# A change to a kernel

A Trainium2 kernel in raw Bass. Each change is traced through the code before it is run; then its result is given, and at the end why.

## The reference

~~~python
import numpy as np
import jax
import jax.numpy as jnp
def _softmax(x, axis=-1):
    return jax.nn.softmax(x, axis=axis)
def _gelu(x):
    return jax.nn.gelu(x, approximate=True)
def _silu(x):
    return jax.nn.silu(x)
def _sigmoid(x):
    return jax.nn.sigmoid(x)
def _layernorm(x, axis=-1, eps=1e-05):
    m = jnp.mean(x, axis=axis, keepdims=True)
    v = jnp.var(x, axis=axis, keepdims=True)
    return (x - m) / jnp.sqrt(v + eps)
def _scatter_add(tgt, idx, src, axis=0):
    return tgt.at[idx].add(src)
def _segment_sum(src, seg, n):
    return jax.ops.segment_sum(src, seg, n)
kernel_name = 'mk_gnn_ffn_d1_gnn_r8_130099'
def setup_inputs(seed: int=0):
    np.random.seed(seed)
    _w = jnp.asarray
    def _rec_inputs():
        import jax
        import jax.numpy as jnp
        _gk = jax.random.key(seed)
        x = -0.0006008 + 1.001 * jax.random.normal(jax.random.fold_in(_gk, 1), (6250, 256), jnp.float32)
        _s = jax.random.randint(jax.random.fold_in(_gk, 2), (50000,), 0, 6250, jnp.int32)
        _d = jax.random.randint(jax.random.fold_in(_gk, 3), (50000,), 0, 6250, jnp.int32)
        _loop = jnp.arange(6250, dtype=jnp.int32)
        src = jnp.concatenate([_s, _d, _loop])
        dst = jnp.concatenate([_d, _s, _loop])
        _o = jnp.argsort(dst, stable=True)
        src = src[_o]
        dst = dst[_o]
        return (x, src, dst)
    x, src, dst = _rec_inputs()
    def _L0_gnn_setup():
        import jax, jax.numpy as jnp
        import numpy as np
        N_NODES = 1250
        N_EDGES = 20000
        D = 256
        P = 2.0
        key = jax.random.key(seed)
        k1, k2, k3, k4 = jax.random.split(key, 4)
        X = jax.random.normal(k1, (N_NODES, D), dtype=jnp.float32)
        edge_index = jax.random.randint(k2, (2, N_EDGES), 0, N_NODES, dtype=jnp.int64)
        scale = 1.0 / np.sqrt(D)
        W_root = jax.random.normal(k3, (D, D), dtype=jnp.float32) * scale
        W_neigh = jax.random.normal(k4, (D, D), dtype=jnp.float32) * scale
        b = jnp.zeros((D,), dtype=jnp.float32)
        return {'X': X, 'edge_index': edge_index, 'W_root': W_root, 'W_neigh': W_neigh, 'b': b}
    _L0_gnn_all = _L0_gnn_setup()
    _L0_gnn_in = {k: v for k, v in _L0_gnn_all.items() if k in ('W_root', 'W_neigh', 'b')}
    del _L0_gnn_all
    def _L0_ffn_setup():
        import jax, jax.numpy as jnp
        import numpy as np
        E, D, H, TOP_K = (6, 256, 256, 2)
        ROUTER_H = D // 2
        key = jax.random.key(seed)
        ks = jax.random.split(key, 12)
        s = 1.0 / np.sqrt(D)
        sh = 1.0 / np.sqrt(H)
        sr = 1.0 / np.sqrt(ROUTER_H)
        return {'features': jax.random.normal(ks[0], (8, 512, D), dtype=jnp.float32), 'router_w1': jax.random.uniform(ks[1], (D, ROUTER_H), jnp.float32, -s, s), 'router_b1': jnp.zeros((ROUTER_H,), jnp.float32), 'router_w2': jax.random.uniform(ks[2], (ROUTER_H, E), jnp.float32, -sr, sr), 'router_b2': jnp.zeros((E,), jnp.float32), 'expert_w1': jax.random.uniform(ks[3], (E, D, H), jnp.float32, -s, s), 'expert_b1': jnp.zeros((E, H), jnp.float32), 'expert_w2': jax.random.uniform(ks[4], (E, H, H), jnp.float32, -sh, sh), 'expert_b2': jnp.zeros((E, H), jnp.float32), 'expert_w3': jax.random.uniform(ks[5], (E, H, D), jnp.float32, -sh, sh), 'expert_b3': jnp.zeros((E, D), jnp.float32)}
    _L0_ffn_all = _L0_ffn_setup()
    _L0_ffn_in = {k: v for k, v in _L0_ffn_all.items() if k in ('router_w1', 'router_b1', 'router_w2', 'router_b2', 'expert_w1', 'expert_b1', 'expert_w2', 'expert_b2', 'expert_w3', 'expert_b3')}
    del _L0_ffn_all
    return {'x': x, 'src': src, 'dst': dst, 'L0_gnn_W_root': _L0_gnn_in['W_root'], 'L0_gnn_W_neigh': _L0_gnn_in['W_neigh'], 'L0_gnn_b': _L0_gnn_in['b'], 'L0_ffn_router_w1': _L0_ffn_in['router_w1'], 'L0_ffn_router_b1': _L0_ffn_in['router_b1'], 'L0_ffn_router_w2': _L0_ffn_in['router_w2'], 'L0_ffn_router_b2': _L0_ffn_in['router_b2'], 'L0_ffn_expert_w1': _L0_ffn_in['expert_w1'], 'L0_ffn_expert_b1': _L0_ffn_in['expert_b1'], 'L0_ffn_expert_w2': _L0_ffn_in['expert_w2'], 'L0_ffn_expert_b2': _L0_ffn_in['expert_b2'], 'L0_ffn_expert_w3': _L0_ffn_in['expert_w3'], 'L0_ffn_expert_b3': _L0_ffn_in['expert_b3']}
def reference(x, src, dst, L0_gnn_W_root, L0_gnn_W_neigh, L0_gnn_b, L0_ffn_router_w1, L0_ffn_router_b1, L0_ffn_router_w2, L0_ffn_router_b2, L0_ffn_expert_w1, L0_ffn_expert_b1, L0_ffn_expert_w2, L0_ffn_expert_b2, L0_ffn_expert_w3, L0_ffn_expert_b3):
    import jax
    import jax.numpy as jnp
    def _L0_gnn_ref(X, edge_index, W_root, W_neigh, b):
        import jax, jax.numpy as jnp
        import numpy as np
        N_NODES = 1250
        N_EDGES = 20000
        D = 256
        P = 2.0
        n = X.shape[0]
        row, col = (edge_index[0], edge_index[1])
        ones = jnp.ones((row.shape[0],), dtype=X.dtype)
        deg = jax.ops.segment_sum(ones, row, num_segments=n)
        denom = jnp.maximum(deg, 1.0)[:, None]
        neigh_sum = jax.ops.segment_sum(X[col], row, num_segments=n)
        neigh_mean = neigh_sum / denom
        H = jax.nn.relu(X @ W_root + neigh_mean @ W_neigh + b)
        diffs = jnp.abs(H[row] - H[col]) ** P
        gg = jax.ops.segment_sum(diffs, row, num_segments=n) / denom
        return jnp.tanh(gg)
    def _L0_ffn_ref(features, router_w1, router_b1, router_w2, router_b2, expert_w1, expert_b1, expert_w2, expert_b2, expert_w3, expert_b3):
        import jax, jax.numpy as jnp
        import numpy as np
        E, D, H, TOP_K = (6, 256, 256, 2)
        ROUTER_H = D // 2
        rh = jax.nn.relu(features @ router_w1 + router_b1)
        expert_logits = jax.nn.softmax(rh @ router_w2 + router_b2, axis=-1)
        top_w, top_i = jax.lax.top_k(expert_logits, TOP_K)
        routing_weights = jax.nn.softmax(top_w, axis=-1)
        h1 = jax.nn.relu(jnp.einsum('bsd,edh->bseh', features, expert_w1) + expert_b1)
        h2 = jax.nn.relu(jnp.einsum('bseh,ehf->bsef', h1, expert_w2) + expert_b2)
        expert_out = jnp.einsum('bsef,efo->bseo', h2, expert_w3) + expert_b3
        sel = jnp.take_along_axis(expert_out, top_i[:, :, :, None], axis=2)
        combined = jnp.sum(sel * routing_weights[..., None], axis=2)
        return combined
    edge_index = jnp.stack([src, dst])
    x = x + _L0_gnn_ref(_layernorm(x, axis=-1), edge_index, L0_gnn_W_root, L0_gnn_W_neigh, L0_gnn_b)
    x = x + _L0_ffn_ref(_layernorm(x, axis=-1)[None], L0_ffn_router_w1, L0_ffn_router_b1, L0_ffn_router_w2, L0_ffn_router_b2, L0_ffn_expert_w1, L0_ffn_expert_b1, L0_ffn_expert_w2, L0_ffn_expert_b2, L0_ffn_expert_w3, L0_ffn_expert_b3)[0]
    return x
_drawn_inputs = setup_inputs
def setup_inputs(seed=0):
    import zlib
    import numpy as np
    out = dict(_drawn_inputs(seed))
    spreads = {'L0_gnn_b': (0.0, 0.1),
     'L0_ffn_router_b1': (0.0, 0.1),
     'L0_ffn_router_b2': (0.0, 0.1),
     'L0_ffn_expert_b1': (0.0, 0.767),
     'L0_ffn_expert_b2': (0.0, 0.325),
     'L0_ffn_expert_b3': (0.0, 0.1)}
    factors = {}
    for name, (base, spread) in spreads.items():
        noise = np.random.default_rng([zlib.crc32(name.encode()), seed]).standard_normal(out[name].shape)
        drawn = base * np.exp(spread * noise) if base else spread * noise
        out[name] = jnp.asarray(drawn.astype(out[name].dtype))
    for name, factor in factors.items():
        out[name] = (out[name] * factor).astype(out[name].dtype)
    return out
~~~

## The kernel

This version passes the check below. Parts that the changes do not touch are left out, as marked.

~~~python
from contextlib import ExitStack
import concourse.bass as bass
from concourse import mybir
F32 = mybir.dt.float32
F16 = mybir.dt.float16
I32 = mybir.dt.int32
U32 = mybir.dt.uint32
ALU = mybir.AluOpType
ACT = mybir.ActivationFunctionType
AX_X = mybir.AxisListType.X
P = 128
EPS = 1e-5
SQUARES = 6
HOTS = 6
BANKS = 4
LAG = 3
TOP_PAD = 8
GROUP = 4
# ... lines 19 to 24 left out
class Queue:
    def __init__(self, lane):
        self.steps, self.lane, self.seen = [], lane, {}
    def put(self, issue, after=(), lane=None, by=1):
        waits = []
        for other, value in after:
            if self.seen.get(id(other), 0) < value:
                self.seen[id(other)] = value
                waits.append((other.sem, value))
        lane = lane or self.lane
        self.steps.append((waits, issue, lane.sem, by))
        return lane.add(by)
    def dma(self, lane, out, in_, after=()):
        return self.put(lambda e: e.dma_start(out, in_), after, lane, 16)
    def prepare(self, issue, after=()):
        self.steps.append(([(other.sem, value) for other, value in after], issue, None, 0))
    def wait(self, event):
        self.steps.append(([(event[0].sem, event[1])], None, None, 0))
# ... lines 43 to 50 left out
def gnn_moe_kernel(nc, x, src, dst, w_root, w_neigh, b_gnn, rw1, rb1, rw2, rb2,
                   ew1, eb1, ew2, eb2, ew3, eb3, out):
    N, D = x.shape
    E = src.shape[0]
    NE, _, HID = ew1.shape
    RH = rw1.shape[1]
    KD = D // P
    KH = HID // P
    NB = -(-N // P)
# ... lines 60 to 69 left out
    NT = ((E + C * NB * (R8 - 1)) // R8 + NB * (RT - 1)) // RT
# ... lines 71 to 77 left out
    with ExitStack() as ctx:
# ... lines 79 to 83 left out
        h_table = nc.dram_tensor("h_table", [NB * P, D], F32, kind="Internal").ap()
# ... lines 85 to 101 left out
        free = node[:, :, :].rearrange("p b d -> p (b d)")
# ... lines 103 to 117 left out
        upto, count, nrow, cum, row0, base, before, move = (take_cb() for _ in range(8))
# ... lines 119 to 124 left out
        ident = sb("ident", [P, P])
        below = sb("below", [P, P])
        ones = sb("ones", [P, P])
# ... lines 128 to 138 left out
        stats = sb("stats", [P, NB, 6])
        mv = sb("mv", [P, NB, 2])
        rstd = sb("rstd", [P, NB])
# ... lines 142 to 148 left out
        ps = [ctx.enter_context(nc.psum_tensor(f"ps{i}", [P, 512], F32)) for i in range(8)]
# ... lines 150 to 218 left out
        v_shift, v_picks, v_term, t_place = {}, {}, {}, {}
# ... lines 220 to 283 left out
        at = 0
# ... lines 285 to 360 left out
        def layer_norm_steps(stat_events, b0=0, n=NB):
            var, root, quot = (nsc[:, i, b0:b0 + n] for i in range(3))
            v0 = dve.put(lambda e: e.tensor_scalar(var, mv[:, b0:b0 + n, 1], EPS, None, ALU.add), after=stat_events)
            a0 = act.put(lambda e: e.activation(root, var, ACT.Sqrt), after=[v0])
            yield a0
            v1 = dve.put(lambda e: e.reciprocal(quot, root), after=[a0])
            v1 = dve.put(lambda e: e.tensor_tensor(quot, quot, var, ALU.mult), after=[v1])
            v1 = dve.put(lambda e: e.tensor_tensor(root, root, quot, ALU.add), after=[v1])
            v1 = dve.put(lambda e: e.tensor_scalar(root, root, 0.5, None, ALU.mult), after=[v1])
            yield dve.put(lambda e: e.reciprocal(rstd[:, b0:b0 + n], root), after=[v1])
        stat = [dve.put(lambda e, b=b: e.bn_stats(stats[:, b, :], node[:, b, :]), after=[got_x]) for b in range(NB)]
        v = [dve.put(lambda e, b=b: e.bn_aggr(mv[:, b, :], stats[:, b, :]), after=[stat[b]]) for b in range(NB)]
        _, v_rstd = layer_norm_steps(v)
        l_tab = lane("l_tab")
        CH = 7
        xn_at = {}
        def root_product(b):
            for j in range(KD):
                pe.put(lambda e, b=b, j=j: e.matmul(ps[6 + b % 2][:, 0:D], lhs[:, b % 2, j * P:(j + 1) * P],
                                                    wg[:, j, :], start=(j == 0), stop=False),
                       after=[moved[b], got_wg] + ([r_at[b - 2]] if b >= 2 else []))
            prod[b] = pe.put(lambda e, b=b: e.matmul(ps[6 + b % 2][:, 0:D], ones[0:1, :], bg[:, :],
                                                     start=False, stop=True))
            r_at[b] = act.put(lambda e, b=b: e.activation(node[:, b, :], ps[6 + b % 2][:, 0:D], ACT.Copy),
                              after=[prod[b], xn_written])
        for b in range(NB):
            xn_at[b] = v_xn = dve.put(lambda e, b=b: e.tensor_scalar(node[:, b, :], node[:, b, :], mv[:, b, 0:1], rstd[:, b:b + 1],
                                                          ALU.subtract, ALU.mult), after=[v_rstd])
            if b % CH == CH - 1 or b == NB - 1:
                b0 = b - b % CH
                xn_written = sp.dma(l_tab, xn_table[b0 * P:(b + 1) * P, :].rearrange("(b p) d -> p b d", p=P),
                                    node[:, b0:b + 1, :], after=[v_xn])
        turned, moved, prod, r_at = {}, {}, {}, {}
        def root_block(b):
            if b < NB:
                for j in range(KD):
                    turned[b] = pe.put(lambda e, j=j: e.transpose(ps[4 + b % 2][:, j * P:(j + 1) * P],
                                                                  node[:, b, j * P:(j + 1) * P], ident[:, :]),
                                       after=[xn_at[b], c_id] + ([moved[b - 2]] if b >= 2 else []))
                moved[b] = act.put(lambda e: e.activation(lhs[:, b % 2, 0:D], ps[4 + b % 2][:, 0:D], ACT.Copy),
# ... lines 401 to 404 left out
        whole, rest = divmod(NT, P)
# ... lines 406 to 408 left out
        if rest:
            listed = sp.dma(l_list, loaded_tiles[0:rest, whole, :], tiles_of[whole * P:NT, :])
        per = 512 // P
        for j in range(TJ):
            n = min(P, NT - j * P)
            t_list = pe.put(lambda e, j=j, n=n: e.transpose(
                ps[j // per][:, (j % per) * P:(j % per) * P + n], loaded_tiles[0:n, j, :], ident[0:n, 0:n]),
# ... lines 416 to 426 left out
        def edge_pass(table, table_written, width, first, square, beside=None):
            ready = dve.put(lambda e: e.memset(acc, 0.0), after=first + [scattered])
# ... lines 429 to 436 left out
            def add(k):
                def issue(e):
                    block = acc[:, bass.ds(place_of[k], width)]
                    return e.tensor_tensor(block, ps[k % BANKS][:, 0:width], block, ALU.add)
                added[k] = dve.put(issue, after=[summed[k], added.get(k - 1, ready)])
            for k in range(NT + LAG):
                if LAG <= k:
                    load_offset(k - LAG)
                if k < NT:
                    def free(depth):
# ... lines 447 to 449 left out
                    got[k] = pool.put(lambda e, k=k, row=row: e.indirect_dma_start(
                        out=row, out_offset=None, in_=table,
                        in_offset=bass.IndirectOffsetOnAxis(ap=idx[:, k:k + 1], axis=0)),
                        after=[v_idx, table_written] + free(ring), lane=l_row[slot], by=16)
                    hot_at[k] = dve.put(lambda e, k=k: e.tensor_scalar(
                        hot[:, k % HOTS, :], iota[:, :], local[:, k:k + 1], None, ALU.is_equal),
                        after=[v_local, c_iota] + free(HOTS))
                    need = [got[k], hot_at[k]]
                    moving, total = rows1[:, slot, :], ps[k % BANKS][:, 0:width]
                    if square:
                        squared[k] = act.put(lambda e, row=row, sq=sq: e.activation(rows2[:, sq, :], row, ACT.Square),
                                             after=[got[k]] + free(SQUARES))
                        need.append(squared[k])
                        moving = rows2[:, slot:sq + 1:sq - slot, :]
                        total = total.rearrange("p (a w) -> p a w", a=2)
                    need += [added[k - BANKS]] if k >= BANKS else list(first)
                    summed[k] = pe.put(lambda e, k=k, moving=moving, total=total: e.matmul(
                        total, hot[:, k % HOTS, :], moving, start=True, stop=True), after=need)
# ... lines 468 to 478 left out
        turned, moved, prod, h_at, v_mean, h_written = {}, {}, {}, {}, {}, None
# ... lines 480 to 483 left out
        def neighbour_product(b):
            nonlocal h_written
            for j in range(KD):
                prod[b] = pe.put(lambda e, b=b, j=j: e.matmul(
                    ps[HD + b % HD][:, 0:D], left[:, b % HD, j * P:(j + 1) * P], wg[:, KD + j, :],
                    start=(j == 0), stop=(j == KD - 1)), after=[moved[b]] + ([h_at[b - HD]] if b >= HD else []))
# ... lines 490 to 492 left out
            h_at[b] = act.put(lambda e, b=b: e.activation(node[:, b, :], pre[:, b % HD, :], ACT.Relu),
                              after=[v_pre])
            if b % CH == CH - 1 or b == NB - 1:
                b0 = b - b % CH
                h_written = sp.dma(l_tab, h_table[b0 * P:(b + 1) * P, :].rearrange("(b p) d -> p b d", p=P),
                                   node[:, b0:b + 1, :], after=[h_at[b], xn_written])
        for b in range(NB + 1):
            if b < NB:
                v_mean[b] = dve.put(lambda e, b=b: e.tensor_scalar(
                    mean[:, b % HD, :], by_block[:, b, 0:D], rden[:, b:b + 1], None, ALU.mult),
                    after=[v_rden] + ([turned[b - HD]] if b >= HD else []))
                for j in range(KD):
                    turned[b] = pe.put(lambda e, b=b, j=j: e.transpose(
                        ps[b % HD][:, j * P:(j + 1) * P], mean[:, b % HD, j * P:(j + 1) * P], ident[:, :]),
                        after=[v_mean[b]] + ([moved[b - HD]] if b >= HD else [sums1]))
                moved[b] = act.put(lambda e, b=b: e.activation(left[:, b % HD, :], ps[b % HD][:, 0:D], ACT.Copy),
# ... lines 509 to 511 left out
        sums2 = edge_pass(h_table, h_written, W2, [h_at[NB - 1], prod[NB - 1]], True)
        groups = [range(g, min(g + GROUP, NB)) for g in range(0, NB, GROUP)]
        cut = [0, 5, 10, len(groups)]
        chunks = [range(groups[i][0], groups[j - 1][-1] + 1) for i, j in zip(cut, cut[1:])]
        tiles_in = [(2 * P * len(c) + NE * (P - 1)) // P for c in chunks]
        tile0 = [sum(tiles_in[:s]) for s in range(len(chunks) + 1)]
        XT = tile0[-1]
        CB, CT = max(len(c) for c in chunks), max(tiles_in)
        assert CT <= P
        W12 = KD * HID + KH * HID + 2 * KH
        REC = W12 + KH * D + D
        at = 0
# ... lines 524 to 537 left out
        r1 = carve(KD, RH)
        r2 = carve(NE)
        NBR = 2 * NE * KH + 1
        bias_rows = carve(P)[0:NBR, :]
        row_b2 = carve(NE)[0:1, :]
        bias_cols = carve(NBR)
        br1 = bias_cols[:, 2 * NE * KH:NBR]
        xn = [carve(GROUP, D) for _ in range(2)]
        xnT = [carve(GROUP, KD, P) for _ in range(2)]
        rh = carve(GROUP * P)
        logits = carve(NB, TOP_PAD)
        gate = carve(2, NB)
        y_row = carve(2, NB, dt=U32)
        shift = carve(NB)
        lane_no = carve(1)
        routed = -(-at // W2)
        tok = carve(XT, dt=U32)
        rec_at = carve(XT, dt=I32)
        top, top_i, pick = (carve(CB, TOP_PAD) for _ in range(3))
        scal = carve(6, CB)
        chosen = carve(2, CB)
        picked = carve(2, NE * CB)
        member, total, cumul, place = (carve(NE * CB) for _ in range(4))
        spot, lane_f, tile_f = (carve(2, CB) for _ in range(3))
        spot_i, part_i = (carve(2 * CB, dt=I32) for _ in range(2))
        ex = carve(8, NE)
        ex_i = carve(NE, dt=I32)
        tile_hot = carve(CB * CT).bitcast(F16)
        past = carve(CT, NE - 1)
        sorting = -(-at // W2)
        row_b3 = carve(NE * D)[0:1, :]
        records = carve(NE, REC)
        records_flat = records.rearrange("p a b -> p (a b)")
        loaded = -(-at // W2)
        xT = carve(2, KD * P)
        h1, h2 = carve(KH * P), carve(KH * P)
        YB, YG, XR = 3, 6, 4
        y_out = carve(YB, D)
        y_in = carve(YG, D)
        assert at <= NB * W2
        wbuf = arena[:, 0:2 * W12].rearrange("p (r w) -> p r w", r=2)
        xg = arena[:, 2 * W12:2 * W12 + XR * D].rearrange("p (r d) -> p r d", r=XR)
        lane_hot = arena[:, 4 * 4 * D:4 * 4 * D + CB * P // 2].bitcast(F16).rearrange("p (b m) -> p b m", b=CB)
        assert 4 * 4 * D + CB * P <= SLOTS * W1 + 2 * D and 2 * W12 + XR * D <= 4 * 4 * D
        xn_at, xn_out, turned2, moved2, rh_at, log_ps, log_at, xnT_read = ({} for _ in range(8))
        sorted_at, gate_at, ready = {}, {}, {}
# ... lines 584 to 586 left out
        def load_router():
            clear = [x1_at[routed]]
            sp.dma(l_rw, r1, rw1.rearrange("(k p) n -> p k n", p=P), after=clear)
            sp.dma(l_rw, r2, rw2)
            sp.dma(l_rw, bias_rows[0:NE * KH, :], eb1.rearrange("e (k p) -> (e k) p", p=P))
# ... lines 592 to 600 stand in the diff
        def load_experts():
            clear = [x1_at[loaded]]
            for ex_ in range(NE):
                for at_, a in ((0, ew1), (KD * HID, ew2), (W12, ew3)):
                    sp.dma(l_ew, records[:, ex_, at_:at_ + KH * D].rearrange("p (k n) -> p k n", k=KH),
                           a[ex_].rearrange("(k p) n -> p k n", p=P), after=clear)
            ready["ew"] = sp.dma(l_ew, row_b3, eb3.rearrange("(a e) n -> a (e n)", a=1))
        def spread_biases():
            b3_at = {}
            clear = [x1_at[loaded]]
            for i in range(2):
                a = act.put(lambda e, i=i: e.activation(
                    records[:, :, W12 - 2 * KH + i * KH:W12 - KH + i * KH],
# ... lines 614 to 675 stand in the diff
            b0, n = blocks[0], len(blocks)
            lg = logits[:, b0:b0 + n, :]
            shape = [P, n, TOP_PAD]
            top_u = top_i.bitcast(U32)
            pk = pick[:, 0:n, :]
            s_sum, s_p1, s_p2, s_w1, s_w2, s_d = (scal[:, i, 0:n] for i in range(6))
            v = log_at[blocks[-1] // GROUP]
            was = [sorted_at[s - 1]] if s else [x1_at[sorting]]
            for i in range(n):
                v_t = dve.put(lambda e, i=i: e.max(top[:, i, :], lg[:, i, :]), after=[v] + was)
            yield
            for i in range(n):
                v_t = dve.put(lambda e, i=i: e.max_index(top_u[:, i, :], top[:, i, :], lg[:, i, :]), after=[v_t])
            yield
# ... lines 690 to 694 left out
            yield
            v = dve.put(lambda e: e.tensor_reduce(s_sum, pk[:, :, 0:NE], AX_X, ALU.add), after=[a])
            v = dve.put(lambda e: e.reciprocal(s_p1, s_sum), after=[v])
            v = dve.put(lambda e: e.tensor_tensor(s_p2, s_p2, s_p1, ALU.mult), after=[a2, v])
# ... lines 699 to 702 left out
            by_expert = [P, NE, n]
            is_ = [picked[:, c, 0:NE * n].rearrange("p (a b) -> p a b", a=NE) for c in range(2)]
            mem, tot, cum, plc = (t[:, 0:NE * n].rearrange("p (a b) -> p a b", a=NE)
                                  for t in (member, total, cumul, place))
            for c in range(2):
                v_is = dve.put(lambda e, c=c: e.tensor_tensor(
# ... lines 709 to 724 stand in the diff
            yield
            v = dve.put(lambda e: e.memset(prev[:, 0:1], 0.0), after=[v])
            v = dve.put(lambda e: e.tensor_copy(prev[:, 1:NE], cum[:, 0:NE - 1, n - 1]), after=[v])
            v = dve.put(lambda e: e.tensor_tensor(own, cum[:, :, n - 1], prev, ALU.subtract), after=[v])
            v = dve.put(lambda e: e.tensor_scalar(ex_i, own, float(P - 1), None, ALU.add), after=[v])
            v = dve.put(lambda e: e.tensor_scalar(ex_i, ex_i, 7, None, ALU.logical_shift_right), after=[v])
            v = dve.put(lambda e: e.tensor_copy(tiles, ex_i), after=[v])
            v = dve.put(lambda e: e.tensor_tensor_scan(upto_t, tiles, tiles, 0.0, ALU.add, ALU.bypass), after=[v])
            v = dve.put(lambda e: e.tensor_tensor(first_t, upto_t, tiles, ALU.subtract), after=[v])
            v = dve.put(lambda e: e.scalar_tensor_tensor(off, first_t, float(P), prev, ALU.mult, ALU.subtract),
                        after=[v])
            yield
# ... lines 737 to 743 stand in the diff
            for c in range(2):
                v = dve.put(lambda e, c=c: e.tensor_reduce(spot[:, c, 0:n], is_[c].rearrange("p a b -> p b a"),
                                                           AX_X, ALU.add), after=[v_p])
            spots = spot_i.rearrange("p (c b) -> p c b", c=2)[:, :, 0:n]
            parts = part_i.rearrange("p (c b) -> p c b", c=2)[:, :, 0:n]
            v = dve.put(lambda e: e.tensor_copy(y_row[:, :, b0:b0 + n], spot[:, :, 0:n]), after=[v])
            yield
# ... lines 751 to 753 left out
            v = dve.put(lambda e: e.tensor_scalar(parts, spots, 7, None, ALU.logical_shift_right), after=[v])
            v = dve.put(lambda e: e.tensor_copy(tile_f[:, :, 0:n], parts), after=[v])
            v = dve.put(lambda e: e.tensor_tensor(
                past[:, 0:nt, :], iota[:, 0:nt].unsqueeze(2).to_broadcast([P, nt, NE - 1]),
                upto_t[:, 0:NE - 1].unsqueeze(1).to_broadcast([P, nt, NE - 1]), ALU.is_ge), after=[v])
# ... lines 759 to 765 stand in the diff
            for c in range(2):
                yield
                v = dve.put(lambda e, c=c: e.tensor_tensor(
                    th[:, 1, :, :], iota[:, 0:nt].unsqueeze(1).to_broadcast(wide),
                    tile_f[:, c, 0:n].unsqueeze(2).to_broadcast(wide), ALU.is_equal), after=[v] + hot_read)
                dve.put(lambda e: e.tensor_scalar(th[:, 0, :, :], th[:, 1, :, :], lane_no, None, ALU.mult),
                        after=[v, ready["token"]])
                v = dve.put(lambda e: e.tensor_tensor(
                    th[:, 1, :, :], th[:, 1, :, :], iota[:, b0:b0 + n].unsqueeze(2).to_broadcast(wide), ALU.mult),
                    after=[dve.lane.add(0)])
                yield
                v = dve.put(lambda e, c=c: e.tensor_tensor(
                    lane_hot[:, 0:n, :], iota[:, :].unsqueeze(1).to_broadcast([P, n, P]),
# ... lines 779 to 791 stand in the diff
        l_xr = [lane("l_xr0"), lane("l_xr1")]
        xr = arena[:, 0:2 * XG * D].rearrange("p (h r d) -> p h r d", h=2, r=XG)
        XD = 8
        mid = arena[:, 2 * XG * D:2 * XG * D + XD * D].rearrange("p (r d) -> p r d", d=D)
        x1_at, tanh_at, prod_at, got_xr, stat = {}, {}, {}, {}, {}
        v_half = dve.put(lambda e: e.tensor_scalar(deg[:, :], deg[:, :], 0.5, None, ALU.mult), after=[sums2, v_rden])
        def reload_x(g):
            b, nb = g * XG, min(XG, NB - g * XG)
            full = min(nb, NB - 1 - b)
            free = [x1_at[b - XG - 1]] if g >= 2 else [sums2]
            if full:
                got_xr[g] = sp.dma(l_xr[g % 2], xr[:, g % 2, 0:full, :],
                                   x[b * P:(b + full) * P, :].rearrange("(b p) d -> p b d", p=P), after=free)
            if full < nb:
                zr = pool.put(lambda e: e.memset(xr[:, g % 2, full, :], 0.0), after=free)
                got_xr[g] = sp.dma(l_xr[g % 2], xr[0:LAST, g % 2, full, :], x[(NB - 1) * P:N, :], after=[zr])
        def half_products(b):
            t1 = mid[:, b % XD, :]
            v = dve.put(lambda e: e.scalar_tensor_tensor(t1, node[:, b, :], deg[:, b:b + 1], sq[:, b, 0:D],
                                                         ALU.mult, ALU.subtract),
                        after=[v_half, h_at[NB - 1]] + ([x1_at[b - XD]] if b >= XD else []))
            prod_at[b] = pool.put(lambda e: e.tensor_tensor(t1, t1, node[:, b, :], ALU.mult), after=[v])
        def finish_x1(b):
            t1 = mid[:, b % XD, :]
            v = dve.put(lambda e: e.scalar_tensor_tensor(t1, t1, 2.0, sq[:, b, D:W2], ALU.mult, ALU.add),
                        after=[prod_at[b]])
            tanh_at[b] = act.put(lambda e: e.activation(t1, t1, ACT.Tanh, scale=rden[:, b:b + 1]), after=[v])
        def add_x(b):
            g, i = divmod(b, XG)
            x1_at[b] = pool.put(lambda e: e.tensor_tensor(node[:, b, :], mid[:, b % XD, :], xr[:, g % 2, i, :],
                                                          ALU.add), after=[tanh_at[b], got_xr[g], prod_at[b]])
        def stats_x1(b):
            stat[b] = dve.put(lambda e: e.bn_stats(stats[:, b, :], node[:, b, :]), after=[x1_at[b]])
        routing, sorting_now, started, asked = [], [], 0, False
        def behind(done):
            nonlocal started, asked
            if done >= routed and not asked:
                load_router()
                asked = True
            if sorting_now and next(sorting_now[0], "end") == "end":
                sorting_now.pop(0)
            if done % 2 == 0 and done < NB - 1:
# ... lines 834 to 846 stand in the diff
        SKEW = 2
        for i in range(NB + 3 * SKEW):
            b = i - 2 * SKEW
            if 0 <= b < NB:
                add_x(b)
# ... lines 852 to 854 left out
                    load_experts()
            if i < NB:
                half_products(i)
            if 0 <= i - SKEW < NB:
                finish_x1(i - SKEW)
# ... lines 860 to 868 stand in the diff
        l_y = [lane(f"l_y{i}") for i in range(YB)]
        l_back = [lane(f"l_back{i}") for i in range(YG)]
        l_out = lane("l_out")
        got_x1, turned, moved, copied, t1_at, h1_at, t2_at, h2_at, t3_at, y_at, y_sent = ({} for _ in range(11))
        dve_rec, pe_rec = {}, {}
        chunk_of = [s for s, c in enumerate(tiles_in) for _ in range(c)]
        def record_of(k, engine, kept):
            def issue(e):
                kept[k] = nc.values_load(rec_at[0:1, k:k + 1], engines=[engine], min_val=0, max_val=(NE - 1) * REC,
                                         skip_runtime_bounds_check_because="a tile's expert is below NE")
            return issue
        def fetch(k):
            s = chunk_of[k]
            last = chunks[s][-1] // GROUP
            got_x1[k] = pool.put(lambda e: e.indirect_dma_start(
                out=xg[:, k % XR, :], out_offset=None, in_=xn_table,
                in_offset=bass.IndirectOffsetOnAxis(ap=tok[:, k:k + 1], axis=0)),
                after=[sorted_at[s], xn_out[last], xn_out[last - 1], done1] + ([turned[k - XR]] if k >= XR else []),
                lane=l_x[k % XR], by=16)
# ... lines 888 to 896 stand in the diff
            copied[k] = dve.put(lambda e: e.tensor_copy(wbuf[:, k % 2, :], records_flat[:, bass.ds(dve_rec[k], W12)]),
                                after=[ready["records"], done1] + ([h2_at[k - 2]] if k >= 2 else []))
        def layer(k, bank, left_at, moving, free, out_h, out_free, bias_at):
            for m in range(KH):
                for j in range(KD):
                    left = left_at + j * HID + m * P
                    t = pe.put(lambda e, m=m, j=j, left=left: e.matmul(
                        ps[bank][:, m * P:(m + 1) * P], wbuf[:, k % 2, left:left + P], moving[:, j * P:(j + 1) * P],
                        start=(j == 0), stop=(j == KD - 1)), after=free)
            for m in range(KH):
                a = act.put(lambda e, m=m: e.activation(
                    out_h[:, m * P:(m + 1) * P], ps[bank][:, m * P:(m + 1) * P], ACT.Relu,
                    bias=wbuf[:, k % 2, bias_at + m:bias_at + m + 1]), after=[t] + out_free)
# ... lines 910 to 931 stand in the diff
        back, added = {}, {}
        def bring_back(b):
            s = [b in c for c in chunks].index(True)
            for c in range(2):
                i = 2 * b + c
                back[i] = pool.put(lambda e, c=c, i=i: e.indirect_dma_start(
                    out=y_in[:, i % YG, :], out_offset=None, in_=y_table[s],
                    in_offset=bass.IndirectOffsetOnAxis(ap=y_row[:, c, b:b + 1], axis=0)),
                    after=[y_sent[tile0[s + 1] - 1 - j] for j in range(YB)] + [done1]
                    + ([added[i - YG]] if i >= YG else []), lane=l_back[i % YG], by=16)
        def add_back(b):
            nonlocal stored
            for c in range(2):
                i = 2 * b + c
                added[i] = dve.put(lambda e, c=c, i=i: e.scalar_tensor_tensor(
                    node[:, b, :], y_in[:, i % YG, :], gate[:, c, b:b + 1], node[:, b, :], ALU.mult, ALU.add),
                    after=[back[i]] + ([added[i - 1]] if c else []))
            g = b // GROUP
            if b == groups[g][-1]:
                b0 = groups[g][0]
                full = b + 1 if b < NB - 1 else b
                if full > b0:
                    stored = sp.dma(l_out, out[b0 * P:full * P, :].rearrange("(b p) d -> p b d", p=P),
                                    node[:, b0:full, :], after=[added[i]])
# ... lines 956 to 961 left out
        for k in range(2):
            turn(k)
            weights(k)
        layer1(0)
# ... lines 966 to 975 stand in the diff
            if k + 1 < XT:
                layer1(k + 1)
            if k:
                finish(k - 1)
# ... lines 980 to 985 stand in the diff
                before_ = chunks[s - 1]
                space = (tiles_in[s] - 4) / len(before_)
                for i, b in enumerate(before_):
                    at_ = 4 + int(i * space)
# ... lines 990 to 994 left out
        for i, b in enumerate(chunks[-1]):
# ... lines 996 to 999 left out
        for done in (stored, h_written, seg_out, list_zeroed, scattered, *xn_out.values(), *y_sent.values()):
            sp.wait(done)
# ... lines 1002 to 1020 left out
def kernel(**inputs):
# ... lines 1022 to 1026 left out
    for name in _INS:
        a = np.ascontiguousarray(inputs[name])
        arrays[f"in_{name}"] = a
        args.append(nc.dram_tensor(f"in_{name}", a.shape, mybir.dt.from_np(a.dtype), kind="ExternalInput").ap())
    args.append(nc.dram_tensor("result", arrays["in_x"].shape, F32, kind="ExternalOutput").ap())
    gnn_moe_kernel(nc, *args)
    done = run_bass_kernel_spmd(nc, [arrays], core_ids=[0])
    return done.results[0]["result"]
~~~

## The check

Each version is built for the chip and then run in the instruction-level simulator with its race detector on. The run must end, and the outputs must be finite and agree with the reference within bounds. A version can fail by a data race, a semaphore race, a deadlock, NaN or inf, wrong values, a read of memory that it has not written, or a refusal by the build. The simulator fills memory that was never written with NaN and refuses most reads of bytes that still belong to an earlier tile. The race detector takes semaphore waits and drains, with what follows from them, as order. Queue order serves between TensorE's matmuls and transposes, except in the row-tile case below; on another engine it does not order a compute instruction's write after an earlier compute instruction's read, whatever the distance. It also counts as data races, when nothing orders them, two engines on one PSUM bank and 32-partition quadrant, reads included; two matmuls from different row tiles of one tiling mode into one bank and quadrant; and two Pool instructions in which different Q7 cores both read or both write the same 16 partitions, the cores being counted from each operand's start partition. A wait on an engine's compute instruction covers its earlier compute instructions. Most reads of SBUF or PSUM bytes last written under another tensor's name are refused, padding included.

## Change 1, to the kernel above

~~~diff
--- before.py
+++ after.py
@@ -592,9 +592,9 @@
             sp.dma(l_rw, bias_rows[NE * KH:2 * NE * KH, :], eb2.rearrange("e (k p) -> (e k) p", p=P))
             sp.dma(l_rw, bias_rows[2 * NE * KH:NBR, :], rb1.rearrange("(a n) -> a n", a=1))
             ready["rw"] = sp.dma(l_rw, row_b2, rb2.rearrange("(a n) -> a n", a=1))
-            t = pe.put(lambda e: e.transpose(ps[2][:, 0:NBR], bias_rows, ident[0:NBR, 0:NBR]),
+            t = pe.put(lambda e: e.transpose(ps[5][:, 0:NBR], bias_rows, ident[0:NBR, 0:NBR]),
                        after=[ready["rw"], sums2])
-            ready["bias"] = act.put(lambda e: e.activation(bias_cols, ps[2][:, 0:NBR], ACT.Copy), after=[t])
+            ready["bias"] = act.put(lambda e: e.activation(bias_cols, ps[5][:, 0:NBR], ACT.Copy), after=[t])
             ready["pad"] = dve.put(lambda e: e.memset(logits, -1e30), after=clear)
             ready["token"] = pool.put(lambda e: e.iota(lane_no, [[0, 1]], base=0, channel_multiplier=1,
                                                        allow_small_or_imprecise_dtypes=True), after=clear)
@@ -614,62 +614,71 @@
                     bias_cols[:, i * NE * KH:(i + 1) * NE * KH].rearrange("p (e k) -> p e k", e=NE), ACT.Copy),
                     after=clear + [ready["bias"]])
             for ex_ in range(NE):
-                t = pe.put(lambda e, ex_=ex_: e.matmul(ps[4 + ex_ % 2][:, 0:D], ones[0:1, :],
+                t = pe.put(lambda e, ex_=ex_: e.matmul(ps[ex_ % 2][:, 0:D], ones[0:1, :],
                                                        row_b3[:, ex_ * D:(ex_ + 1) * D], start=True, stop=True),
                            after=[ready["ew"], sums2] + ([b3_at[ex_ - 2]] if ex_ >= 2 else []))
                 b3_at[ex_] = act.put(lambda e, ex_=ex_: e.activation(
-                    records[:, ex_, W12 + KH * D:REC], ps[4 + ex_ % 2][:, 0:D], ACT.Copy), after=[t])
+                    records[:, ex_, W12 + KH * D:REC], ps[ex_ % 2][:, 0:D], ACT.Copy), after=[t])
             ready["records"] = b3_at[NE - 1]
-        def route(g):
+        scale_at = {}
+        def route(g, done):
             blocks = groups[g]
             b0, n = blocks[0], len(blocks)
-            for b in blocks:
-                v = dve.put(lambda e, b=b: e.bn_aggr(mv[:, b, :], stats[:, b, :]), after=[stat[b]])
-            rest = layer_norm_steps([v], b0, n)
-            next(rest)
-            yield
-            v_rstd = next(rest)
-            v_shift = dve.put(lambda e: e.scalar_tensor_tensor(
-                shift[:, b0:b0 + n], mv[:, b0:b0 + n, 0], -1.0, rstd[:, b0:b0 + n], ALU.mult, ALU.mult),
-                after=[v_rstd])
+            if g not in scale_at:
+                z = max(h for h in range(g, len(groups)) if groups[h][-1] <= done)
+                span = groups[z][-1] + 1 - b0
+                scale_at.update((h, None) for h in range(g, z + 1))
+                for b in range(b0, b0 + span):
+                    v = dve.put(lambda e, b=b: e.bn_aggr(mv[:, b, :], stats[:, b, :]), after=[stat[b]])
+                rest = layer_norm_steps([v], b0, span)
+                next(rest)
+                yield
+                v = next(rest)
+                v = dve.put(lambda e: e.scalar_tensor_tensor(
+                    shift[:, b0:b0 + span], mv[:, b0:b0 + span, 0], -1.0, rstd[:, b0:b0 + span], ALU.mult, ALU.mult),
+                    after=[v])
+                scale_at.update((h, v) for h in range(g, z + 1))
+            else:
+                yield
             for i, b in enumerate(blocks):
                 xn_at[g] = act.put(lambda e, i=i, b=b: e.activation(
                     xn[g % 2][:, i, :], node[:, b, :], ACT.Identity, bias=shift[:, b:b + 1], scale=rstd[:, b:b + 1]),
-                    after=[v_shift, x1_at[routed]] + ([turned2[g - 2], xn_out[g - 2]] if g >= 2 else []))
+                    after=[scale_at[g], x1_at[routed]] + ([turned2[g - 2], xn_out[g - 2]] if g >= 2 else []))
             yield
             xn_out[g] = sp.dma(l_xn[g % 2], xn_table[b0 * P:(b0 + n) * P, :].rearrange("(b p) d -> p b d", p=P),
                                xn[g % 2][:, 0:n, :], after=[xn_at[g], sums2])
             for j in range(0, n, 2):
-                bank, m = ps[j // 2], min(2, n - j)
+                bank, m = ps[4], min(2, n - j)
+                free = [moved] if j else [moved2[g - 1]] if g else [sums2]
                 for i in range(m):
                     for k in range(KD):
                         at = (i * KD + k) * P
                         turned2[g] = pe.put(lambda e, i=i, j=j, k=k, at=at, bank=bank: e.transpose(
                             bank[:, at:at + P], xn[g % 2][:, j + i, k * P:(k + 1) * P], ident[:, :]),
-                            after=[xn_at[g]] + ([moved2[g - 1]] if g else [sums2]))
+                            after=[xn_at[g]] + free)
                 moved = act.put(lambda e, j=j, m=m, bank=bank: e.activation(
                     xnT[g % 2][:, j:j + m, :, :].rearrange("p b k m -> p (b k m)"), bank[:, 0:m * D], ACT.Copy),
                     after=[turned2[g]] + ([xnT_read[g - 2]] if g >= 2 else []))
             moved2[g] = moved
             yield
             for k in range(KD):
-                t = pe.put(lambda e, k=k: e.matmul(ps[2][:, 0:n * P], r1[:, k, :], xnT[g % 2][:, 0:n, k, :],
+                t = pe.put(lambda e, k=k: e.matmul(ps[5][:, 0:n * P], r1[:, k, :], xnT[g % 2][:, 0:n, k, :],
                                                    start=(k == 0), stop=(k == KD - 1)),
                            after=[moved2[g], ready["bias"]] + ([rh_at[g - 1]] if g else []))
             xnT_read[g] = t
-            rh_at[g] = act.put(lambda e: e.activation(rh[:, 0:n * P], ps[2][:, 0:n * P], ACT.Relu, bias=br1),
+            rh_at[g] = act.put(lambda e: e.activation(rh[:, 0:n * P], ps[5][:, 0:n * P], ACT.Relu, bias=br1),
                                after=[t] + ([log_ps[g - 1]] if g else []))
             yield
             for i in range(n):
-                pe.put(lambda e, i=i: e.matmul(ps[3][:, i * TOP_PAD:i * TOP_PAD + NE], rh[:, i * P:(i + 1) * P], r2,
+                pe.put(lambda e, i=i: e.matmul(ps[6][:, i * TOP_PAD:i * TOP_PAD + NE], rh[:, i * P:(i + 1) * P], r2,
                                                start=True, stop=False),
                        after=[rh_at[g]] + ([log_at[g - 1]] if g else []))
-                log_ps[g] = pe.put(lambda e, i=i: e.matmul(ps[3][:, i * TOP_PAD:i * TOP_PAD + NE], ones[0:1, :],
+                log_ps[g] = pe.put(lambda e, i=i: e.matmul(ps[6][:, i * TOP_PAD:i * TOP_PAD + NE], ones[0:1, :],
                                                            row_b2, start=False, stop=True))
             yield
             log_at[g] = dve.put(lambda e: e.tensor_copy(
                 logits[:, b0:b0 + n, 0:NE],
-                ps[3][:, 0:n * TOP_PAD].rearrange("p (i m) -> p i m", m=TOP_PAD)[:, :, 0:NE]),
+                ps[6][:, 0:n * TOP_PAD].rearrange("p (i m) -> p i m", m=TOP_PAD)[:, :, 0:NE]),
                 after=[log_ps[g], ready["pad"]])
         def sort_chunk(s):
             blocks, nt = chunks[s], tiles_in[s]
@@ -709,16 +718,16 @@
                     is_[c], iota[:, 0:NE].unsqueeze(2).to_broadcast(by_expert),
                     chosen[:, c, 0:n].unsqueeze(1).to_broadcast(by_expert), ALU.is_equal), after=[v])
             v_m = dve.put(lambda e: e.tensor_tensor(mem, is_[0], is_[1], ALU.add), after=[v_is])
-            t_b = pe.put(lambda e: e.matmul(ps[6][:, 0:NE * n], below[:, :], member[:, 0:NE * n],
+            t_b = pe.put(lambda e: e.matmul(ps[7][:, 0:NE * n], below[:, :], member[:, 0:NE * n],
                                             start=True, stop=True), after=[v_m, sums2] + was)
-            t_a = pe.put(lambda e: e.matmul(ps[7][:, 0:NE * n], ones[:, :], member[:, 0:NE * n],
+            t_a = pe.put(lambda e: e.matmul(ps[7][:, 256:256 + NE * n], ones[:, :], member[:, 0:NE * n],
                                             start=True, stop=True))
             yield
             v = dve.put(lambda e: e.tensor_scalar(s_w1, s_w2, 1.0, None, ALU.add), after=[a])
             v = dve.put(lambda e: e.reciprocal(gate[:, 0, b0:b0 + n], s_w1), after=[v])
             gate_at[s] = dve.put(lambda e: e.tensor_tensor(gate[:, 1, b0:b0 + n], s_w2, gate[:, 0, b0:b0 + n],
                                                            ALU.mult), after=[v])
-            v = dve.put(lambda e: e.tensor_copy(total[:, 0:NE * n], ps[7][:, 0:NE * n]), after=[t_a])
+            v = dve.put(lambda e: e.tensor_copy(total[:, 0:NE * n], ps[7][:, 256:256 + NE * n]), after=[t_a])
             v = dve.put(lambda e: e.tensor_tensor_scan(cumul[:, 0:NE * n], total[:, 0:NE * n], total[:, 0:NE * n],
                                                        0.0, ALU.add, ALU.bypass), after=[v])
             prev, own, tiles, upto_t, first_t, off = (ex[:, i, :] for i in range(6))
@@ -737,7 +746,7 @@
             v = dve.put(lambda e: e.tensor_tensor(plc, cum, tot, ALU.subtract), after=[v])
             v = dve.put(lambda e: e.tensor_tensor(plc, plc, off.unsqueeze(2).to_broadcast(by_expert), ALU.add),
                         after=[v])
-            v = dve.put(lambda e: e.tensor_tensor(place[:, 0:NE * n], place[:, 0:NE * n], ps[6][:, 0:NE * n],
+            v = dve.put(lambda e: e.tensor_tensor(place[:, 0:NE * n], place[:, 0:NE * n], ps[7][:, 0:NE * n],
                                                   ALU.add), after=[v, t_b])
             for c in range(2):
                 v_p = dve.put(lambda e, c=c: e.tensor_tensor(is_[c], is_[c], plc, ALU.mult), after=[v])
@@ -759,7 +768,7 @@
             v = dve.put(lambda e: e.tensor_reduce(cumul[:, 0:nt], past[:, 0:nt, :], AX_X, ALU.add), after=[v])
             v = ready["rec", s] = dve.put(lambda e: e.tensor_scalar(
                 rec_at[:, tile0[s]:tile0[s] + nt], cumul[:, 0:nt], float(REC), None, ALU.mult), after=[v])
-            assert NB <= 2048
+            assert NB <= 2048 and NE * CB <= 256
             th = tile_hot[:, 0:2 * n * nt].rearrange("p (a b j) -> p a b j", a=2, b=n)
             wide = [P, n, nt]
             hot_read = []
@@ -779,13 +788,13 @@
                     lane_f[:, c, 0:n].unsqueeze(2).to_broadcast([P, n, P]), ALU.is_equal), after=[v, sums2])
                 for i in range(n):
                     t = pe.put(lambda e, c=c, i=i: e.matmul(
-                        ps[6][:, 0:2 * nt].rearrange("p (a j) -> p a j", a=2), lane_hot[:, i, :], th[:, :, i, :],
+                        ps[7][:, 0:2 * nt].rearrange("p (a j) -> p a j", a=2), lane_hot[:, i, :], th[:, :, i, :],
                         start=(c == 0 and i == 0), stop=(c == 1 and i == n - 1)), after=[v])
                 hot_read = [t]
             yield
-            v = dve.put(lambda e: e.tensor_copy(cumul[:, 0:nt], ps[6][:, 0:nt]), after=[t])
+            v = dve.put(lambda e: e.tensor_copy(cumul[:, 0:nt], ps[7][:, 0:nt]), after=[t])
             sorted_at[s] = dve.put(lambda e: e.scalar_tensor_tensor(
-                tok[:, tile0[s]:tile0[s] + nt], ps[6][:, nt:2 * nt], float(P), cumul[:, 0:nt], ALU.mult, ALU.add),
+                tok[:, tile0[s]:tile0[s] + nt], ps[7][:, nt:2 * nt], float(P), cumul[:, 0:nt], ALU.mult, ALU.add),
                 after=[v])
         sq = acc.rearrange("p (b w) -> p b w", w=W2)
         XG = 4
@@ -834,13 +843,13 @@
                 return
             under_way = list(routing)
             if asked and started < len(groups) and groups[started][-1] <= done:
-                routing.append(route(started))
+                routing.append(route(started, done))
                 next(routing[-1])
                 started += 1
             for r in under_way:
                 if next(r, "end") == "end":
                     routing.remove(r)
-                    if started - len(routing) in cut[1:-1]:
+                    if started - len(routing) in cut[1:]:
                         sorting_now.append(sort_chunk(cut.index(started - len(routing)) - 1))
         reload_x(0)
         reload_x(1)
@@ -860,9 +869,9 @@
             if i >= 3 * SKEW:
                 stats_x1(i - 3 * SKEW)
                 behind(i - 3 * SKEW)
-        while routing or started < len(groups):
+        spread_biases()
+        while 0 not in sorted_at:
             behind(NB - 1)
-        spread_biases()
         done1 = x1_at[NB - 1]
         y_table = [nc.dram_tensor(f"y_table{s}", [c * P, D], F32, kind="Internal").ap() for s, c in enumerate(tiles_in)]
         l_x = [lane(f"l_x{i}") for i in range(XR)]
@@ -888,9 +897,9 @@
         def turn(k):
             for j in range(KD):
                 turned[k] = pe.put(lambda e, j=j: e.transpose(
-                    ps[k % 2][:, j * P:(j + 1) * P], xg[:, k % XR, j * P:(j + 1) * P], ident[:, :]),
-                    after=[got_x1[k]] + ([moved[k - 2]] if k >= 2 else [moved2[len(groups) - 1]]))
-            moved[k] = act.put(lambda e: e.activation(xT[:, k % 2, :], ps[k % 2][:, 0:D], ACT.Copy),
+                    ps[0][:, j * P:(j + 1) * P], xg[:, k % XR, j * P:(j + 1) * P], ident[:, :]),
+                    after=[got_x1[k]] + ([moved[k - 1]] if k else [ready["records"]]))
+            moved[k] = act.put(lambda e: e.activation(xT[:, k % 2, :], ps[0][:, 0:D], ACT.Copy),
                                after=[turned[k], done1] + ([t1_at[k - 2]] if k >= 2 else []))
         def weights(k):
             dve.prepare(record_of(k, mybir.EngineType.DVE, dve_rec), after=[ready["rec", chunk_of[k]]])
@@ -910,22 +919,22 @@
             return t, a
         def layer1(k):
             t1_at[k], h1_at[k] = layer(
-                k, 2, 0, xT[:, k % 2, :], [moved[k], copied[k]] + ([h1_at[k - 1]] if k else [rh_at[len(groups) - 1]]),
+                k, 1, 0, xT[:, k % 2, :], [moved[k], copied[k]] + ([h1_at[k - 1]] if k else []),
                 h1, [t2_at[k - 1]] if k else [done1], W12 - 2 * KH)
         def layer2(k):
             t2_at[k], h2_at[k] = layer(
-                k, 3, KD * HID, h1, [h1_at[k]] + ([h2_at[k - 1]] if k else [log_at[len(groups) - 1]]),
+                k, 2, KD * HID, h1, [h1_at[k]] + ([h2_at[k - 1]] if k else []),
                 h2, [t3_at[k - 1]] if k else [done1], W12 - KH)
         def layer3(k):
             pe.prepare(record_of(k, mybir.EngineType.PE, pe_rec), after=[ready["rec", chunk_of[k]]])
             for j in range(KH):
                 t3_at[k] = pe.put(lambda e, j=j: e.matmul(
-                    ps[4 + k % 2][:, 0:D], h2[:, j * P:(j + 1) * P],
+                    ps[3][:, 0:D], h2[:, j * P:(j + 1) * P],
                     records_flat[:, bass.ds(pe_rec[k] + (W12 + j * D), D)], start=(j == 0), stop=(j == KH - 1)),
-                    after=[h2_at[k], ready["records"]] + ([y_at[k - 2]] if k >= 2 else []))
+                    after=[h2_at[k], ready["records"]] + ([y_at[k - 1]] if k else []))
         def finish(k):
             y_at[k] = dve.put(lambda e: e.tensor_tensor(
-                y_out[:, k % YB, :], ps[4 + k % 2][:, 0:D], records_flat[:, bass.ds(dve_rec[k] + (W12 + KH * D), D)],
+                y_out[:, k % YB, :], ps[3][:, 0:D], records_flat[:, bass.ds(dve_rec[k] + (W12 + KH * D), D)],
                 ALU.add), after=[t3_at[k], done1] + ([y_sent[k - YB]] if k >= YB else []))
             s = chunk_of[k]
             y_sent[k] = sp.dma(l_y[k % YB], y_table[s][(k - tile0[s]) * P:(k - tile0[s] + 1) * P, :], y_out[:, k % YB, :], after=[y_at[k]])
@@ -966,10 +975,6 @@
         for k in range(XT):
             s = chunk_of[k]
             j = k - tile0[s]
-            if k == 2:
-                sorting_now.append(sort_chunk(len(chunks) - 1))
-            if sorting_now and next(sorting_now[0], "end") == "end":
-                sorting_now.pop(0)
             if k + 2 < XT:
                 turn(k + 2)
             layer2(k)
@@ -980,6 +985,8 @@
             if k + 2 < XT:
                 weights(k + 2)
             layer3(k)
+            if sorting_now or routing or started < len(groups):
+                behind(NB - 1)
             if k + AHEAD < XT:
                 fetch(k + AHEAD)
             if s:
~~~

### Trace

1. Hunks in order.
- `load_router`: bias transpose and its copy move from ps[2] to ps[5].
- `spread_biases`: b3 matmuls move from ps[4]/ps[5] to ps[0]/ps[1].
- `route(g, done)`: one norm computation for a span of groups, kept in `scale_at`; transposes use ps[4] alone, router matmul ps[5], logits ps[6].
- `sort_chunk`: t_b at ps[7][:, 0:NE*n], t_a at ps[7][:, 256:...], hot matmuls ps[7]; assert extended.
- `behind`: passes `done`; `cut[1:]` starts all three sorts.
- After the main loop: `spread_biases()` first, then `while 0 not in sorted_at`.
- `turn`: ps[0] only, waits `moved[k-1]` or `ready["records"]`. Layers 1, 2, 3 use ps[1], ps[2], ps[3]; `finish` reads ps[3].
- Expert loop: the explicit last sort is removed, `behind(NB - 1)` follows `layer3(k)`.

2. Sizes. NB = 49, so 13 groups, the last with one block. cut = [0, 5, 10, 13], chunks of 20, 20 and 9 blocks. tiles_in = 5882//128 = 45, 45, and 3066//128 = 23. XT = 113, tile0 = [0, 45, 90, 113]. NE*CB = 120, so the new assert holds; t_a ends at column 376 and the hot product at 90, both inside one 512-column bank.

3. Bias hunk. The transpose into ps[5] waits `sums2`. Earlier users of banks 4 to 7 include the root transposes and the root and neighbour products; the second edge pass takes `[h_at[NB - 1], prod[NB - 1]]` as `first`, so `sums2` follows them. The router matmul on ps[5] waits `ready["bias"]`, the ACT read. Ordered.

4. `spread_biases`: ex_ 0 and 1 wait `ready["ew"]` and `sums2`; ex_ 2 to 5 wait `b3_at[ex_ - 2]`. Banks 0 and 1 were last used by the edge pass, read by DVE adds up to `sums2`. Does `ready["ew"]` exist at this earlier call? The call still stands after the main loop, which contains `load_experts()`; its condition is left out, but the loop has ended either way.

5. Span logic. The printed carves give routed = 12 (about 5667 words), sorting = 17, loaded = 41. At done = 12 the router load is asked for and the call returns as even. At done = 13, route(0, 13): groups[2][-1] = 11 ≤ 13, z = 2, span = 12. `stat[b]` exists for 0 to 11, since `stats_x1` precedes `behind`. Group values are None while the leader sits at its first yield. At done = 15, route(1) is created, finds 1 in `scale_at` and yields; then route(0), in `under_way`, sets the real event. Route(1) resumes at done = 17, after that. Can a follower read None? Not while it needs a later call than its leader's resume, and `under_way` is copied before the append. Route(3) at done = 19 gives z = 4; route(5) at 23 gives z = 5; later ones are single. The last is route(12) at done = 48.

6. Norm data. The scratch `nsc`, `rstd` and `shift` columns b0:b0+span are disjoint between leaders. `layer_norm_steps([v])` waits the last `bn_aggr`, covering the earlier ones on DVE. `shift` lies in acc words near blocks 10 and 11. Their sq readers are DVE ops; the DVE has already waited `x1_at[13]` for its statistics, and that event follows `finish_x1(13)` through `tanh_at`, so those reads are complete.

7. ps[4]. For j = 0 the wait is `sums2` (g = 0) or `moved2[g-1]`; for j = 2 it is `moved`, the ACT copy of the first half. `moved` is assigned at j = 0 before its use at j = 2. Group 12 has n = 1 and only j = 0. Offsets reach (1*2+1)*128+128 = 512. `moved2[g]` is the later copy, covering both. Route(g-1) is always at least one stage ahead and advances first in the list, so `moved2[g-1]`, `rh_at[g-1]`, `log_ps[g-1]` and `log_at[g-1]` all exist when looked up.

8. ps[6]: group 0 waits `rh_at[0]`, which follows `sums2`; later ones wait `log_at[g-1]`. Each start/stop pair is adjacent in the PE queue, so no open group loses its bits.

9. ps[7]. t_b completes with stop=True, then t_a with start=True clears the whole bank's bits. The Trainium skill's PSUM page says such a start clears bits and leaves the data, so the t_b sums remain readable. DVE reads total after t_a, then place after t_b. The first hot matmul waits `v`, a DVE event after both reads. Its start=True clears the bits once; c = 1 accumulates. Does anything else write bank 7 while that group is open across yields? Experts use 0 to 3, routes 4 to 6, and only `sorting_now[0]` advances. The next chunk's t_b waits `was` = `sorted_at[s-1]`, after the last read.

10. Sort timing. Routes 0 to 4 are created at done 13 to 21; route 4 ends five active calls later, at done = 31. `sort_chunk(0)` has 11 printed yields, so it ends near done = 43; the while loop covers the rest. Route 9 (created at done = 39) ends at done = 48, queuing `sort_chunk(1)`. Inside the expert loop it ends near k = 11. Route 12 ends near k = 4, queuing `sort_chunk(2)`, ended near k = 23. `fetch` first needs `sorted_at[1]` for tile 45 and `sorted_at[2]` for tile 90; even a few hidden yields leave ample room. `xn_out[12]` exists by then too. `started - len(routing)` meets 5, 10 and 13 once each.

11. Expert banks. turn(0) waits `ready["records"]`, an ACT event covering all reads of ps[0] and ps[1]. layer1(0) on ps[1] waits `moved[0]`, after it. layer2(0) on ps[2] waits `h1_at[0]`, downstream of `sums2`; ps[3] likewise. Each k then waits `moved[k-1]`, `h1_at[k-1]`, `h2_at[k-1]`, `y_at[k-1]`. Is `y_at[k-1]` set before `layer3(k)`? `finish(k - 1)` stands above it in the loop. The removed waits `moved2`, `rh_at`, `log_at` of the last group guarded only banks now unshared.

12. Overlap of routing with experts. xn, xnT, rh and the sort scratch are carved apart from xT, h1, h2, y_out. lane_hot starts at arena word 4096; wbuf and xg end at 3080. tok and rec_at use separate columns per chunk. `fetch` on xn_table waits `xn_out[last]` and `xn_out[last - 1]`, one on each lane; `xn_at[g]` waits `xn_out[g-2]`, so no later increment can meet that wait. Later groups write other rows, and padding slots have token 0, whose row is in group 0. The old version also left `xn_out[12]` unordered against fetch(0). `add_back` on chunk 0 blocks starts in chunk 1, and follows those blocks' `xn_out` through `y_sent`.

13. Could the interleaving deadlock? Every `after` names an event already put, in one global order which each queue follows, so no cycle can form. The single-bank ps[0] and ps[3] only shorten pipelining.

14. Weighing. No hunk leads to a fault. The riskiest access is t_b and t_a sharing ps[7] with the hot matmuls, closed by the DVE chain to `after=[v]` and by `was`. The gather beside later writes of xn_table remains the residual doubt, closed by row disjointness. The forecast is a pass.

Verdict before the run: it passes the check (chance of passing: 85 in 100).

### Result

The version passed the check.

## Why change 1 passed

A near version gave wrong values:

~~~text
output 0 (6250, 256): relative error 4.940e-01 (under 2e-2 is asked for); farthest at (547, 189): -10.226546287536621 for -0.33911454677581787
~~~

From that version to this one:

~~~diff
--- before.py
+++ after.py
@@ -627,14 +627,14 @@
             if g not in scale_at:
                 z = max(h for h in range(g, len(groups)) if groups[h][-1] <= done)
-                m = groups[z][-1] + 1 - b0
+                span = groups[z][-1] + 1 - b0
                 scale_at.update((h, None) for h in range(g, z + 1))
-                for b in range(b0, b0 + m):
+                for b in range(b0, b0 + span):
                     v = dve.put(lambda e, b=b: e.bn_aggr(mv[:, b, :], stats[:, b, :]), after=[stat[b]])
-                rest = layer_norm_steps([v], b0, m)
+                rest = layer_norm_steps([v], b0, span)
                 next(rest)
                 yield
                 v = next(rest)
                 v = dve.put(lambda e: e.scalar_tensor_tensor(
-                    shift[:, b0:b0 + m], mv[:, b0:b0 + m, 0], -1.0, rstd[:, b0:b0 + m], ALU.mult, ALU.mult),
+                    shift[:, b0:b0 + span], mv[:, b0:b0 + span, 0], -1.0, rstd[:, b0:b0 + span], ALU.mult, ALU.mult),
                     after=[v])
                 scale_at.update((h, v) for h in range(g, z + 1))
~~~

The weak point is the delayed lambda for `shift` in `route`. Queue steps are Python lambdas kept by `put` and issued later, after `route` has run on. A name that is not bound as a default is then read at its final value.

The passing code uses `span`, assigned once, in `shift[:, b0:b0 + span]`. The near version called it `m`, and the same function later runs `bank, m = ps[4], min(2, n - j)`. For the leader `route(0, 13)` the span is 12, but `m` ends at 2. The issued instruction therefore wrote `shift` only for blocks 0 and 1. The `bn_aggr` loop and the call of `layer_norm_steps` had consumed 12 at once, so `mv` and `rstd` were right.

Blocks 2 to 11 then took `bias=shift[:, b:b + 1]` from words that this instruction had not written (the finite result suggests that they held finite old data), so their normalised rows, routing and expert outputs were wrong. The message fits: row 547 lies in block 4, inside that span, and the result is finite with relative error 4.940e-01. Event order was intact, so a value comparison found it.

The rule comes from the code's deferred lambdas, and the message agrees. `b0` and `n` are not rebound in `route` either.

On a chip. No chip run of this version is shown, and a pass in the simulator leaves that open.

The trace in hindsight. The forecast was right, but no step asks which value the deferred `shift` lambda reads. Step 6 assumes full `span` columns, which is true here because `span` is never rebound. Steps 7 to 9 soundly close the bank sharing.

Step 10 is false: "`sort_chunk(0)` has 11 printed yields, so it ends near done = 43". Ten `yield` lines are printed, and two of them stand in a loop that runs twice, so twelve are executed. It therefore needs 13 advances, from done = 32 to done = 44. By the same count the second sort ends at k = 12, not "near k = 11", and the third at k = 25, not "near k = 23". Both are still well before tiles 45 and 90.

Step 10 allows for hidden yields, and step 4 leans on a left-out condition around `load_experts()`. The result settles both, and the xn_table overlap of step 12, for the simulator.

To carry over. When a change adds a size or offset that a deferred lambda reads, check every later assignment to that name in the same function, and whether the lambda binds it as a default. Values passed by call at once can be right while the lambda's are wrong.
